# Deformable-sampling stage: denser band layout of the window weights, with window, copy and apply steps reworked to match

A Trainium2 kernel in raw Bass, reviewed for correctness before it was run.

## The reference

~~~python
import numpy as np
import jax
import jax.numpy as jnp
def _softmax(x, axis=-1):
    return jax.nn.softmax(x, axis=axis)
def _gelu(x):
    return jax.nn.gelu(x, approximate=True)
def _silu(x):
    return jax.nn.silu(x)
def _sigmoid(x):
    return jax.nn.sigmoid(x)
def _layernorm(x, axis=-1, eps=1e-05):
    m = jnp.mean(x, axis=axis, keepdims=True)
    v = jnp.var(x, axis=axis, keepdims=True)
    return (x - m) / jnp.sqrt(v + eps)
def _scatter_add(tgt, idx, src, axis=0):
    return tgt.at[idx].add(src)
def _segment_sum(src, seg, n):
    return jax.ops.segment_sum(src, seg, n)
kernel_name = 'mk_conv_preact_d2_conv_nchw256_r4_3fde74'
def setup_inputs(seed: int=0):
    np.random.seed(seed)
    _w = jnp.asarray
    def _rec_inputs():
        import jax
        import jax.numpy as jnp
        _gk = jax.random.key(seed)
        x = -0.0002091 + 1 * jax.random.normal(jax.random.fold_in(_gk, 1), (32, 64, 56, 56), jnp.float32)
        return x
    x = _rec_inputs()
    def _L0_conv_setup():
        import jax, jax.numpy as jnp
        import numpy as np
        from jax import lax
        EPS = 1e-05
        NEG_SLOPE = 0.01
        @jax.custom_vjp
        def bin_active(x):
            return jnp.sign(x)
        def _ba_fwd(x):
            return (jnp.sign(x), x)
        def _ba_bwd(x, g):
            scale = jnp.where((x >= 1.0) | (x <= -1.0), 0.01, 1.0)
            return (g * scale,)
        bin_active.defvjp(_ba_fwd, _ba_bwd)
        def channel_shuffle(x, groups=2):
            n, c, h, w = x.shape
            x = x.reshape(n, groups, c // groups, h, w)
            x = jnp.swapaxes(x, 1, 2)
            return x.reshape(n, c, h, w)
        def gconv3x3(x, w, stride=1, groups=2):
            return lax.conv_general_dilated(x, w, window_strides=(stride, stride), padding=((1, 1), (1, 1)), feature_group_count=groups, dimension_numbers=('NCHW', 'OIHW', 'NCHW'))
        def batchnorm_train(x, gamma, beta):
            mean = jnp.mean(x, axis=(0, 2, 3), keepdims=True)
            var = jnp.var(x, axis=(0, 2, 3), keepdims=True)
            xn = (x - mean) * lax.rsqrt(var + EPS)
            return xn * gamma[None, :, None, None] + beta[None, :, None, None]
        def leaky_relu(x):
            return jnp.where(x >= 0, x, NEG_SLOPE * x)
        key = jax.random.key(seed)
        ks = jax.random.split(key, 3)
        in_planes, planes = (64, 32)
        x = jax.random.normal(ks[0], (32, in_planes, 56, 56), dtype=jnp.float32)
        w1 = jax.random.normal(ks[1], (planes, in_planes // 2, 3, 3), dtype=jnp.float32) * 0.05
        w2 = jax.random.normal(ks[2], (planes, 2 * planes // 2, 3, 3), dtype=jnp.float32) * 0.05
        g1 = jnp.ones((planes,), jnp.float32)
        b1 = jnp.zeros((planes,), jnp.float32)
        g2 = jnp.ones((2 * planes,), jnp.float32)
        b2 = jnp.zeros((2 * planes,), jnp.float32)
        g3 = jnp.ones((planes,), jnp.float32)
        b3 = jnp.zeros((planes,), jnp.float32)
        return {'x': x, 'w1': w1, 'w2': w2, 'g1': g1, 'b1': b1, 'g2': g2, 'b2': b2, 'g3': g3, 'b3': b3}
    _L0_conv_all = _L0_conv_setup()
    _L0_conv_in = {k: v for k, v in _L0_conv_all.items() if k in ('w1', 'w2', 'g1', 'b1', 'g2', 'b2', 'g3', 'b3')}
    del _L0_conv_all
    def _L1_conv_setup():
        import jax, jax.numpy as jnp
        import numpy as np
        C = 64
        G = 8
        K = 9
        DWK = 3
        OFFSET_SCALE = 1.0
        N, H, W = (8, 16, 16)
        key = jax.random.key(seed)
        ks = jax.random.split(key, 6)
        def init(k, shape, fan):
            return jax.random.normal(k, shape, jnp.float32) * fan ** (-0.5)
        return {'x': jax.random.normal(ks[0], (N, C, H, W), jnp.float32), 'dw_w': init(ks[1], (C, 1, DWK, DWK), DWK * DWK), 'dw_b': jnp.zeros((C,), jnp.float32), 'om_w': init(ks[2], (G * K * 3, C), C) * 0.01, 'om_b': jnp.zeros((G * K * 3,), jnp.float32), 'vp_w': init(ks[3], (C, C), C), 'vp_b': jnp.zeros((C,), jnp.float32), 'op_w': init(ks[4], (C, C), C)}
    _L1_conv_all = _L1_conv_setup()
    _L1_conv_in = {k: v for k, v in _L1_conv_all.items() if k in ('dw_w', 'dw_b', 'om_w', 'om_b', 'vp_w', 'vp_b', 'op_w')}
    del _L1_conv_all
    return {'x': x, 'L0_conv_w1': _L0_conv_in['w1'], 'L0_conv_w2': _L0_conv_in['w2'], 'L0_conv_g1': _L0_conv_in['g1'], 'L0_conv_b1': _L0_conv_in['b1'], 'L0_conv_g2': _L0_conv_in['g2'], 'L0_conv_b2': _L0_conv_in['b2'], 'L0_conv_g3': _L0_conv_in['g3'], 'L0_conv_b3': _L0_conv_in['b3'], 'L1_conv_dw_w': _L1_conv_in['dw_w'], 'L1_conv_dw_b': _L1_conv_in['dw_b'], 'L1_conv_om_w': _L1_conv_in['om_w'], 'L1_conv_om_b': _L1_conv_in['om_b'], 'L1_conv_vp_w': _L1_conv_in['vp_w'], 'L1_conv_vp_b': _L1_conv_in['vp_b'], 'L1_conv_op_w': _L1_conv_in['op_w']}
def reference(x, L0_conv_w1, L0_conv_w2, L0_conv_g1, L0_conv_b1, L0_conv_g2, L0_conv_b2, L0_conv_g3, L0_conv_b3, L1_conv_dw_w, L1_conv_dw_b, L1_conv_om_w, L1_conv_om_b, L1_conv_vp_w, L1_conv_vp_b, L1_conv_op_w):
    import jax
    import jax.numpy as jnp
    def _L0_conv_ref(x, w1, w2, g1, b1, g2, b2, g3, b3):
        import jax, jax.numpy as jnp
        import numpy as np
        from jax import lax
        EPS = 1e-05
        NEG_SLOPE = 0.01
        @jax.custom_vjp
        def bin_active(x):
            return jnp.sign(x)
        def _ba_fwd(x):
            return (jnp.sign(x), x)
        def _ba_bwd(x, g):
            scale = jnp.where((x >= 1.0) | (x <= -1.0), 0.01, 1.0)
            return (g * scale,)
        bin_active.defvjp(_ba_fwd, _ba_bwd)
        def channel_shuffle(x, groups=2):
            n, c, h, w = x.shape
            x = x.reshape(n, groups, c // groups, h, w)
            x = jnp.swapaxes(x, 1, 2)
            return x.reshape(n, c, h, w)
        def gconv3x3(x, w, stride=1, groups=2):
            return lax.conv_general_dilated(x, w, window_strides=(stride, stride), padding=((1, 1), (1, 1)), feature_group_count=groups, dimension_numbers=('NCHW', 'OIHW', 'NCHW'))
        def batchnorm_train(x, gamma, beta):
            mean = jnp.mean(x, axis=(0, 2, 3), keepdims=True)
            var = jnp.var(x, axis=(0, 2, 3), keepdims=True)
            xn = (x - mean) * lax.rsqrt(var + EPS)
            return xn * gamma[None, :, None, None] + beta[None, :, None, None]
        def leaky_relu(x):
            return jnp.where(x >= 0, x, NEG_SLOPE * x)
        x = channel_shuffle(x, 2)
        xa, xb = jnp.split(x, 2, axis=1)
        x1 = bin_active(x)
        x1 = gconv3x3(x1, w1, stride=1, groups=2)
        x1 = leaky_relu(x1)
        x2 = batchnorm_train(x1, g1, b1)
        x3 = jnp.concatenate((x2 + xa, xb), axis=1)
        x3 = batchnorm_train(x3, g2, b2)
        x3 = channel_shuffle(x3, 2)
        x4 = bin_active(x3)
        x4 = gconv3x3(x4, w2, stride=1, groups=2)
        x4 = leaky_relu(x4)
        x4 = batchnorm_train(x4, g3, b3)
        x5a, x5b = jnp.split(x3, 2, axis=1)
        return jnp.concatenate((x4 + x5a, x5b), axis=1)
    def _L1_conv_ref(x, dw_w, dw_b, om_w, om_b, vp_w, vp_b, op_w):
        import jax, jax.numpy as jnp
        import numpy as np
        C = 64
        G = 8
        K = 9
        DWK = 3
        OFFSET_SCALE = 1.0
        N, H, W = (8, 16, 16)
        n, c, h, w = x.shape
        cg = c // G
        L = h * w
        xf = x.transpose(0, 2, 3, 1).reshape(n, L, c)
        value = (xf @ vp_w.T + vp_b).reshape(n, L, G, cg)
        om_in = jax.lax.conv_general_dilated(x, dw_w, (1, 1), 'SAME', feature_group_count=c, dimension_numbers=('NCHW', 'OIHW', 'NCHW')) + dw_b[None, :, None, None]
        om = om_in.transpose(0, 2, 3, 1).reshape(n, L, c) @ om_w.T + om_b
        om = om.reshape(n, h, w, G, K * 3)
        off = om[..., :2 * K].reshape(n, h, w, G, K, 2) * OFFSET_SCALE
        mask = om[..., 2 * K:]
        d = jnp.arange(-1, 2, dtype=jnp.float32)
        dy, dx = jnp.meshgrid(d, d, indexing='ij')
        base = jnp.stack([dy.ravel(), dx.ravel()], -1)
        py = jnp.arange(h, dtype=jnp.float32).reshape(1, h, 1, 1, 1) + base[:, 0].reshape(1, 1, 1, 1, K) + off[..., 0]
        px = jnp.arange(w, dtype=jnp.float32).reshape(1, 1, w, 1, 1) + base[:, 1].reshape(1, 1, 1, 1, K) + off[..., 1]
        y0 = jnp.floor(py)
        x0 = jnp.floor(px)
        ty = py - y0
        tx = px - x0
        y0i = y0.astype(jnp.int32)
        x0i = x0.astype(jnp.int32)
        def gather(yi, xi, wgt):
            valid = (yi >= 0) & (yi < h) & (xi >= 0) & (xi < w)
            idx = jnp.clip(yi, 0, h - 1) * w + jnp.clip(xi, 0, w - 1)
            idx = idx.transpose(0, 1, 2, 4, 3).reshape(n, L * K, G)[..., None]
            g = jnp.take_along_axis(value, idx, axis=1)
            g = g.reshape(n, h, w, K, G, cg).transpose(0, 1, 2, 4, 3, 5)
            return g * (wgt * valid)[..., None]
        sampled = gather(y0i, x0i, (1 - ty) * (1 - tx)) + gather(y0i, x0i + 1, (1 - ty) * tx) + gather(y0i + 1, x0i, ty * (1 - tx)) + gather(y0i + 1, x0i + 1, ty * tx)
        out = jnp.einsum('nhwgk,nhwgkc->nhwgc', mask, sampled)
        out = out.reshape(n, L, c) @ op_w.T
        return out.reshape(n, h, w, c).transpose(0, 3, 1, 2)
    def _gn(v, G=32, eps=1e-05):
        B_, C_, H_, W_ = v.shape
        g = v.reshape(B_, G, C_ // G, H_, W_)
        m = jnp.mean(g, axis=(2, 3, 4), keepdims=True)
        s = jnp.var(g, axis=(2, 3, 4), keepdims=True)
        return ((g - m) / jnp.sqrt(s + eps)).reshape(v.shape)
    def _ln_c(v, eps=1e-06):
        m = jnp.mean(v, axis=1, keepdims=True)
        s = jnp.var(v, axis=1, keepdims=True)
        return (v - m) / jnp.sqrt(s + eps)
    def _ln_t(v, eps=1e-05):
        m = jnp.mean(v, axis=-1, keepdims=True)
        s = jnp.var(v, axis=-1, keepdims=True)
        return (v - m) / jnp.sqrt(s + eps)
    def _to_tokens(v):
        B_, C_, H_, W_ = v.shape
        return v.reshape(B_, C_, H_ * W_).transpose(0, 2, 1)
    def _from_tokens(t, like):
        B_, C_, H_, W_ = like.shape
        return t.transpose(0, 2, 1).reshape(B_, C_, H_, W_)
    x = x + _L0_conv_ref(_gn(x), L0_conv_w1, L0_conv_w2, L0_conv_g1, L0_conv_b1, L0_conv_g2, L0_conv_b2, L0_conv_g3, L0_conv_b3)
    x = x + _L1_conv_ref(_gn(x), L1_conv_dw_w, L1_conv_dw_b, L1_conv_om_w, L1_conv_om_b, L1_conv_vp_w, L1_conv_vp_b, L1_conv_op_w)
    return x
_drawn_inputs = setup_inputs
def setup_inputs(seed=0):
    import zlib
    import numpy as np
    out = dict(_drawn_inputs(seed))
    spreads = {'L0_conv_g1': (1.0, 0.2),
     'L0_conv_b1': (0.0, 0.8),
     'L0_conv_g2': (1.0, 0.2),
     'L0_conv_b2': (0.0, 0.1),
     'L0_conv_g3': (1.0, 0.2),
     'L0_conv_b3': (0.0, 0.1),
     'L1_conv_dw_b': (0.0, 0.8),
     'L1_conv_om_b': (0.0, 0.1),
     'L1_conv_vp_b': (0.0, 0.637)}
    factors = {'L1_conv_dw_w': 3.491, 'L1_conv_om_w': 3.482}
    for name, (base, spread) in spreads.items():
        noise = np.random.default_rng([zlib.crc32(name.encode()), seed]).standard_normal(out[name].shape)
        drawn = base * np.exp(spread * noise) if base else spread * noise
        out[name] = jnp.asarray(drawn.astype(out[name].dtype))
    for name, factor in factors.items():
        out[name] = (out[name] * factor).astype(out[name].dtype)
    return out
~~~

## The kernel before

This version passed the check below.

Parts that the change does not touch are left out, as marked.

~~~python
from contextlib import ExitStack
import numpy as np
import concourse.bass as bass
from concourse import mybir
f32 = mybir.dt.float32
i32 = mybir.dt.int32
bf16 = mybir.dt.bfloat16
ALU = mybir.AluOpType
ACT = mybir.ActivationFunctionType
AX = mybir.AxisListType
H = W = 56
HW = H * W
C = 64
CO = 32
S = 2
HH = H // 2
HALF = HH * W
TAPS = 9
PARTS = 3
CR = 7
NCH = HH // CR
CN = CR * W
PW = W + 2
NXB = 4
EPS = 1e-5
SLOPE = 0.01
BN_F = 6
G = 8
GK = G * TAPS
OMC = 3 * GK
LANES = 128
BR = 4
NT = H // BR
TN = BR * W
PIECES = 4
PIECE = HW // PIECES
BN3 = 448
BNP = PIECE // 2
BANK = 512
XL = 64
GS = 4
CT = 5
RT = 5
RP = RT + 1
WP = 172
PC = 2 * BR * RP * 2
BAND = CT * PC
PX = 4
SEEN = (PX + CT - 1) * PC
LINE = GS * SEEN + PC
QB = 36
QC = 64
VSLOT = 7
TP = 2 * W
TILES = HW // TP
VP = W + 5
W3 = OMC + 3 * C + TAPS + 1
G1, B1, G2A, G2B, B2A, B2B, G3, B3 = range(8)
def wait(eng, sem, value):
    if not isinstance(value, int) or value > 0:
        eng.wait_ge(sem, value)
class Kept:
    def __init__(self, nc, ctx, x, x3_d, l2_d, con3, wts3, omb, vpb, pairs):
        def sb(name, shape, dt=f32):
            return ctx.enter_context(nc.sbuf_tensor(name, shape, dt))
        def sem(name):
            return ctx.enter_context(nc.semaphore(name))
        N = NT * pairs
        self.con3, self.wts3, self.omb_d, self.vpb = con3, wts3, omb, vpb
        self.x, self.x3_d, self.l2_d = x, x3_d, l2_d
        self.cst = sb("cst", [128, 2, 128])
        self.wts = sb("wts", [128, W3])
        self.ombt = sb("ombt", [LANES, OMC])
        self.vbt = sb("vbt", [LANES, 2, C])
        self.smat = sb("smat", [128, CT, 128])
        self.y = sb("y", [128, 2, HW])
        self.x3h = sb("x3h", [128, 2, PIECE])
        self.l2h = sb("l2h", [128, 2, PIECE])
        self.xp = sb("xp", [128, PW * PW + 8])
        self.omin = sb("omin", [128, 2, BR, XL])
        self.vbd = sb("vbd", [128, S, 2, VSLOT, GS, G, BR * 2])
        self.eps = sb("eps3", [128, 2])
        self.minus1 = sb("minus1", [LANES, 1])
        self.far = sb("far", [LANES, N])
        self.con_in, self.cleared, self.shifts = map(sem, ("con3_in", "cleared3", "shifts"))
        self.xl_in = [sem("xl_in0"), sem("xl_in1")]
    def load_constants(self, sp):
        sp.dma_start(self.cst[:, :, :], self.con3).then_inc(self.con_in, 16)
        sp.dma_start(self.wts[:, :], self.wts3).then_inc(self.con_in, 16)
        sp.dma_start(self.ombt[:, :], self.omb_d).then_inc(self.con_in, 16)
        for k in range(2):
            sp.dma_start(self.vbt[:, k, :], self.vpb).then_inc(self.con_in, 16)
# ... lines 93 to 102 left out
    def make_shifts(self, dve):
        dve.memset(self.smat[:, :, :], 0.0).then_inc(self.shifts, 1)
        dve.wait_ge(self.con_in, 5 * 16)
        dve.wait_ge(self.shifts, 1)
# ... lines 107 to 113 left out
    def load_piece(self, sp, q, k):
        at = slice(PIECE * k, PIECE * (k + 1))
        sp.dma_start(self.y[:, bass.ts(q % 2, 1), at].rearrange("p a f -> p (a f)"),
                     self.x.rearrange("(q s) c f -> q (s c) f", s=S)[bass.ts(q, 1), :, at].rearrange("a p f -> (a p) f")).then_inc(self.xl_in[k % 2], 16)
        sp.dma_start(self.x3h[:, k % 2, :],
                     self.x3_d.rearrange("(q s) c f -> q (s c) f", s=S)[bass.ts(q, 1), :, at].rearrange("a p f -> (a p) f")).then_inc(self.xl_in[k % 2], 16)
        for s in range(S):
            sp.dma_start(self.l2h[64 * s:64 * s + CO, k % 2, :],
                         self.l2_d[bass.ts(q, 1), CO * s:CO * (s + 1), at].rearrange("a c f -> (a c) f")).then_inc(self.xl_in[k % 2], 16)
def l0_passes(nc, x, w1t, w2t, par, con, l1_d, l2_d, x3_d, ab3, kept, pairs):
    ctx = ExitStack()
    with ctx:
        def sb(name, shape, dt=f32):
            return ctx.enter_context(nc.sbuf_tensor(name, shape, dt))
        def sem(name):
            return ctx.enter_context(nc.semaphore(name))
# ... lines 130 to 155 left out
        cv = [ctx.enter_context(nc.psum_tensor(f"cv{c}", [128, 512], f32)) for c in range(NCH)]
        ps = ctx.enter_context(nc.psum_tensor("ps", [128, 512], f32))
        NX = 4 * 16
# ... lines 159 to 168 left out
        def x_of(p, t):
            return xt[:, buf(p), t, :].rearrange("p a f -> p (a f)")
        def rows(ap):
            return ap.rearrange("p (r w) -> p r w", w=W)
        def settle(eng):
# ... lines 174 to 189 left out
        def conv_chunk(pe, layer, u, c, done):
            for k in range(TAPS):
                for j in range(PARTS):
                    for h in range(2):
                        r = HH * h + CR * c + k // 3
                        mm = pe.matmul(cv[c][64 * h:64 * h + 64, 0:CN], wb[:, layer, j, k, :],
                                       cin[:, u, r:r + CR, k % 3:k % 3 + W],
                                       start=(k == 0 and j == 0), stop=(k == TAPS - 1 and j == PARTS - 1))
            mm.then_inc(done, 1)
        def evacuate(act, u, c, conv, conv_at, done):
            act.wait_ge(conv, conv_at)
# ... lines 201 to 242 left out
        with nc.Block() as block:
# ... lines 244 to 277 left out
            def _(dve):
# ... lines 279 to 304 left out
                def leaky(p, u):
                    dve.wait_ge(evac_ok, NCH * (p + 1))
                    dve.scalar_tensor_tensor(out=lt[:, u, :], in0=lt[:, u, :], scalar=SLOPE, in1=lt[:, u, :],
                                             op0=ALU.mult, op1=ALU.max).then_inc(leaky_ok, 1)
                def moments(p, u):
                    dve.wait_ge(leaky_ok, p + 1)
# ... lines 311 to 318 left out
                    dve.wait_ge(cross_ok, p + 1)
                    dve.tensor_copy(st_x[:, bass.ts(p, 1)], cross[:, u:u + 1]).then_inc(used_ok, 1)
                    dve.wait_ge(used_ok, p + 1)
                def step(p, i, u, groups, stats):
# ... lines 323 to 374 left out
            def _(pe):
                def groups(p):
                    pe.wait_ge(rhs_ok, p + 1)
                    wait(pe, var_ok, p)
                    pe.matmul(ps[:, 0:4], avg[:, 0, :], rhs[:, :, :], start=True, stop=True).then_inc(grp_ok, 1)
                def step(p, i, u, last):
                    pe.wait_ge(sign_ok, p + 1)
# ... lines 382 to 395 left out
        ML, EL, MA, MB, EA, EB, ELA = range(7)
        AV = 8
        V1, COV, V2A, V2B, R1, R2A, R2B, SCA, SCB, A1, T0, T1, KA, KB, ALPHA = range(16, 31)
        with nc.Block() as block:
# ... lines 400 to 460 left out
            def _(pe):
                pe.wait_ge(fold, 4 + 8 + 3 + 3)
                pe.matmul(ps[:, 0:7], avg[:, 1, :], sc[:, 0:7], start=True, stop=True).then_inc(avg_ok, 1)
            @block.gpsimd
            def _(pool):
# ... lines 466 to 480 left out
        NL = 2 * 16
        with nc.Block() as block:
# ... lines 483 to 523 left out
            def _(dve):
                def x3a(p, i, u):
                    wait(dve, sign2_ok, p - 1)
                    dve.tensor_copy(af[:, u, :], aff[:, bass.ts(p, 1), :].rearrange("p a k -> p (a k)")).then_inc(af_ok, 1)
                    dve.wait_ge(x_in2[u], NX * i + NX)
                    dve.wait_ge(af_ok, p + 1)
# ... lines 530 to 532 left out
                def leaky(p, i, u):
                    dve.wait_ge(evac2_ok, NCH * (p + 1))
                    dve.scalar_tensor_tensor(out=lt[:, u, :], in0=lt[:, u, :], scalar=SLOPE, in1=lt[:, u, :],
                                             op0=ALU.mult, op1=ALU.max).then_inc(leaky2_ok, 1)
                    dve.wait_ge(leaky2_ok, p + 1)
                    for c in range(NCH):
# ... lines 539 to 595 left out
        with nc.Block() as block:
            @block.vector
            def _(dve):
# ... lines 599 to 613 left out
                then(dve.tensor_copy(ab3[:, :], ps[:, 0:2]))
            @block.tensor
            def _(pe):
                pe.wait_ge(fold3, 4)
                pe.matmul(ps[:, 0:2], avg[:, 1, :], sc[:, M3:E3 + 1], start=True, stop=True).then_inc(avg3_ok, 1)
                pe.wait_ge(fold3, 9)
                pe.matmul(ps[:, 0:2], avg[:, 2, :], sc[:, A3:K3 + 1], start=True, stop=True).then_inc(avg3_ok, 1)
            @block.gpsimd
            def _(pool):
                pool.wait_ge(var3_ok, 1)
                pool.tensor_scalar(sc[:, R3:R3 + 1], sc[:, V3:V3 + 1], EPS, None, ALU.add).then_inc(eps3_ok, 1)
                pool.wait_ge(eps3_ok, 1)
                pool.tensor_tensor(sc[:, R3:R3 + 1], sc[:, R3:R3 + 1], half[:, 0:1], ALU.pow).then_inc(rstd3_ok, 1)
def l1_pass(nc, ab3, flag, kept, w_d, v_d, out, pairs):
    ctx = ExitStack()
    with ctx:
        def sb(name, shape, dt=f32):
            return ctx.enter_context(nc.sbuf_tensor(name, shape, dt))
        def sem(name):
            return ctx.enter_context(nc.semaphore(name))
        def pm(name, cols):
            return ctx.enter_context(nc.psum_tensor(name, [128, cols], f32))
        N = NT * pairs
        cst, wts, ombt, vbt, smat, y, x3h = (
            kept.cst, kept.wts, kept.ombt, kept.vbt, kept.smat, kept.y, kept.x3h)
        l2h, xp, omin, vbd, eps, minus1, far = (
            kept.l2h, kept.xp, kept.omin, kept.vbd, kept.eps, kept.minus1, kept.far)
        dwt = sb("dwt", [128, 2, TAPS, TN])
        oms = sb("oms", [LANES, 2, 3 * TAPS, BR * G])
        ht = sb("ht", [LANES, 2, 3, 2 * TAPS, BR * G])
        pr = sb("pr", [LANES, 2, 11, 3, 3, BR * G])
        wst = sb("wst", [LANES, GS, BAND])
        abuf = sb("abuf", [128, S, QC * PC])
        vsb = sb("vsb", [LANES, 2, GS, G, BR * 2])
        accs = sb("accs", [128, 2, TN])
        bn3 = sb("bn3", [128, 2 * PIECES, BN_F])
        mv3 = sb("mv3", [128, 2])
        rh3 = sb("rh3", [128, 2])
        g3 = sb("g3", [128, 4])
        spare = sb("spare3", [128, 1])
        om_p = pm("om_p", 2 * BANK)
        win_p = pm("win_p", 2 * BANK)
        acc_p = pm("acc_p", BANK)
        misc = pm("misc", BANK)
        mh_p = pm("mh_p", 2 * BANK)
        mh = mh_p[:, 0:3 * TAPS * BR * G].rearrange("p (a w z) -> p a w z", a=3, w=TAPS)
        image = xp[:, 0:PW * PW].rearrange("p (r w) -> p r w", w=PW)
        omw = wts[:, 0:OMC]
        vpw = wts[:, OMC:OMC + C]
        dww = wts[:, OMC + 3 * C:OMC + 3 * C + TAPS]
        dwb = wts[:, OMC + 3 * C + TAPS:W3]
        band_clear, lines_in = sem("band_clear"), sem("lines_in")
        xl_in = kept.xl_in
        b3_ok, y_ok, bn3_ok, mv3_ok, sq3_ok, rh3_ok, neg3_ok, sq4_ok, vr3_ok, ep3_ok, rs3_ok, nb3_ok, xp_ok = map(sem, (
# ... lines 668 to 677 left out
        a_in, v_out = ([sem(f"{n}{u}") for u in range(2)] for n in ("a_in", "v_out"))
        vb_in = [sem(f"vb_in{u}") for u in range(VSLOT)]
        out_ok = [sem(f"out_ok{k}") for k in range(PIECES)]
        ENDS = [(PIECE * (k + 1) - 1) // TN for k in range(PIECES)]
        LAG = 5
        LOAD_AT = {3: (1, 2), 6: (1, 3), 10: (2, 0), 13: (2, 1)}
        HALVES = 2 * PIECES
        SUM_AT = {0: (0,), 1: (1,), 2: (2,), 3: (3,), 5: (4,), 6: (5,), 7: (6, 7)}
        STATS_AT, GROUPS_AT = 7, 8
        NORM_ROWS = H // 4
        STORE_AT = {9: (0, 0), 12: (0, 1), 2: (1, 2), 5: (1, 3)}
        READS = (32 // PX, 24 // PX)
# ... lines 690 to 699 left out
        with nc.Block() as block:
            @block.sync
            def _(sp):
# ... lines 703 to 708 left out
                def store_piece(q, k):
# ... lines 710 to 712 left out
                    sp.dma_start(out.rearrange("(q s) c f -> q (s c) f", s=S)[bass.ts(q, 1), :, at].rearrange("a p f -> (a p) f"),
                                 y[:, bass.ts(q % 2, 1), at].rearrange("p a f -> p (a f)")).then_inc(out_ok[k], 16)
                def read_weights(i, j, half):
                    D = (NT * i + j) // 2
# ... lines 717 to 719 left out
                    for m in range(READS[half]):
                        seen = bass.AP(lines.tensor, lines.offset + (32 * half + PX * m) * LINE,
                                       [[SEEN, GS * PX], [XL * LINE, S], [1, SEEN]])
                        at = (QB * half + PX * m) * PC
                        sp.dma_start(abuf[GS * PX * m:GS * PX * (m + 1), :, at:at + SEEN], seen).then_inc(a_in[half], 16)
                def write_values(i, j):
                    u = j % 2
                    sp.wait_ge(misc_ok, NT * i + j + 2)
                    sp.sem_inc(passed)
                    wait(sp, vb_in[(j - 2) % VSLOT], 4 * 16 * (2 * i + (j - 2) // VSLOT + 1))
                    sp.dma_start(v_d[u, :].rearrange("(l z) -> l z", l=LANES), vsb[:, u, :, :, :].rearrange("l g c z -> l (g c z)")).then_inc(v_out[u], 16)
                def read_values(i, j):
                    u = j % 2
                    sp.wait_ge(v_out[u], 16 * (turn(i, j) + 1))
                    sp.sem_inc(passed)
                    if NT * i + j >= VSLOT:
                        sp.wait_ge(amat_ok, 2 * ((NT * i + j - VSLOT + 1) // 2) + 2)
                    rows = v_d[u, :]
                    for g in range(GS):
                        src = bass.AP(rows.tensor, rows.offset + BR * 2 * G * g, [[BR * C, 32], [32 * BR * C, 2 * S], [1, BR * 2 * G]])
                        to = vbd[g:g + 125:4, :, :, j % VSLOT, g, :, :].rearrange("p s b c z -> p (s b) (c z)")
                        sp.dma_start(to, src).then_inc(vb_in[j % VSLOT], 16)
                def step(i, j, first, last):
                    read_values(i, j)
# ... lines 744 to 760 left out
                for u in range(2):
                    sp.dma_start(w_d[u, :].rearrange("(l z) -> l z", z=LINE), abuf[:, 0, 0:LINE]).then_inc(lines_in, 16)
                write_values(0, 0)
                for k in range(2):
# ... lines 765 to 775 left out
            def _(dve):
# ... lines 777 to 797 left out
                    dve.tensor_tensor(rh3[:, 1:2], rh3[:, 1:2], mv3[:, 1:2], ALU.add).then_inc(rh3_ok, 1)
                def group_stats(q):
                    dve.tensor_scalar(g3[:, 0:1], misc[:, 480:481], -1.0, None, ALU.mult).then_inc(neg3_ok, 1)
                    dve.wait_ge(neg3_ok, q + 1)
                    dve.tensor_tensor(g3[:, 1:2], misc[:, 480:481], g3[:, 0:1], ALU.mult).then_inc(sq4_ok, 1)
                    dve.wait_ge(sq4_ok, q + 1)
                    dve.tensor_tensor(g3[:, 1:2], g3[:, 1:2], misc[:, 481:482], ALU.add).then_inc(vr3_ok, 1)
                    return dve.tensor_copy(spare[:, :], cst[:, 0, 0:1])
                def copy_values(i, j):
                    u = j % 2
                    wait(dve, v_out[u], 16 * turn(i, j))
                    for h in range(2):
                        at = TN + 2 * C * h
                        ins = dve.tensor_tensor(
                            vsb[:, u, :, :, 4 * h:4 * h + 4].rearrange("p g c a -> p a g c"),
                            misc[:, at:at + 2 * C].rearrange("p (a g c) -> p a g c", g=GS, c=G),
                            vbt[:, :, :].rearrange("p k (b g c) -> p (k b) g c", g=GS, c=G), ALU.add)
                    return ins
                def copy_om(i, j):
                    dve.wait_ge(om_ready, NT * i + j + 1)
                    dve.tensor_tensor(
                        oms[:, j % 2, :, :].rearrange("q w (b k g) -> q (w b) k g", b=2, g=GS),
                        om_p[:, :].rearrange("q (k z) -> q k z", k=BR)[:, :, 0:OMC].rearrange("q k (v g) -> q v k g", g=GS),
                        ombt[:, :].rearrange("q (v g) -> q v g", g=GS).unsqueeze(2).broadcast_to([LANES, 6 * TAPS, BR, GS]),
                        ALU.add).then_inc(om_ok, 1)
                def mask_hats(i, j):
                    wait(dve, pr_ok, 3 * (NT * i + j))
                    dve.wait_ge(hat_ok, NT * i + j + 1)
                    dve.tensor_tensor(mh[:, :, :, :],
                                      oms[:, j % 2, 2 * TAPS:3 * TAPS, :].unsqueeze(1).broadcast_to([LANES, 3, TAPS, BR * G]),
                                      ht[:, j % 2, :, 0:TAPS, :], ALU.mult).then_inc(mh_ok, 1)
                def products(i, j):
                    t = NT * i + j
                    wait(dve, win_ok, t - 1)
                    dve.wait_ge(mh_ok, t + 1)
                    for a, slots in ((1, slice(3, 0, -1)), (0, slice(4, 9, 2)), (2, slice(10, None, -5))):
                        dve.tensor_tensor(
                            pr[:, j % 2, slots, :, :, :].rearrange("p k e x z -> p e k (x z)"),
                            mh[:, a, :, :].rearrange("p (k x) z -> p k (x z)", k=3).unsqueeze(1).broadcast_to([LANES, 3, 3, 3 * BR * G]),
                            ht[:, j % 2, :, TAPS:2 * TAPS, :].rearrange("p e (k x) z -> p e k (x z)", k=3), ALU.mult).then_inc(pr_ok, 1)
                def add_output(i, j):
                    yt = y[:, bass.ts(i % 2, 1), TN * j:TN * (j + 1)].rearrange("p a f -> p (a f)")
                    return dve.tensor_tensor(yt, yt, misc[:, 0:TN], ALU.add)
                def read_misc(p, group=None, value=None, output=None):
                    dve.wait_ge(misc_ready, p + 1)
# ... lines 843 to 884 left out
            def _(pool):
# ... lines 886 to 905 left out
                def merge(i, j):
                    t = NT * i + j
                    rows = lambda at: pr[:, j % 2, at, :, :, :].rearrange("p k e x z -> p k (e x z)")
                    pool.wait_ge(pr_ok, 3 * t + 2)
                    pool.tensor_tensor(rows(slice(2, 4)), rows(slice(2, 4)), rows(slice(8, 5, -2)), ALU.add).then_inc(mg1_ok, 1)
                    pool.wait_ge(pr_ok, 3 * t + 3)
                    pool.wait_ge(mg1_ok, t + 1)
                    pool.tensor_tensor(rows(slice(1, 3)), rows(slice(1, 3)), rows(slice(5, 11, 5)), ALU.add).then_inc(mg_ok, 1)
                def step(i, j, first, last):
                    n = near(i, j, 1, first, last)
# ... lines 916 to 922 left out
                pool.memset(wst[:, :, :], 0.0)
                pool.memset(abuf[:, :, :], 0.0).then_inc(band_clear, 1)
                deviation(0)
                for j in range(4):
# ... lines 927 to 936 left out
            def _(act):
                def normalise(q, m):
                    act.wait_ge(nb3_ok, q + 1)
                    rows = slice(NORM_ROWS * m, NORM_ROWS * (m + 1))
                    act.activation(image[:, 1 + NORM_ROWS * m:1 + NORM_ROWS * (m + 1), 1:1 + W],
                                   y[:, bass.ts(q % 2, 1), :].rearrange("p a (r w) -> p (a r) w", w=W)[:, rows, :],
                                   ACT.Identity, scale=g3[:, 2:3], bias=g3[:, 3:4]).then_inc(xp_ok, 1)
                def taps(i, j):
                    for m in range(4):
                        if norm_needed(j) == m and (j == 0 or norm_needed(j - 1) < m):
                            normalise(i, m)
                    wait(act, dw_ok, NT * i + j - 1)
                    act.wait_ge(xp_ok, 4 * i + norm_needed(j) + 1)
                    for k in range(TAPS):
                        r = BR * j + k // 3
                        ins = act.activation(dwt[:, j % 2, k, :].rearrange("p (r w) -> p r w", w=W),
                                             image[:, r:r + BR, k % 3:k % 3 + W],
                                             ACT.Identity, scale=dww[:, k:k + 1], bias=dwb if k == TAPS - 1 else 0.0)
                    ins.then_inc(tap_ok, 1)
                def hats(i, j):
                    t, u = NT * i + j, j % 2
                    off = oms[:, u, 0:2 * TAPS, :]
                    wait(act, pr_ok, 3 * (t - 1))
                    act.wait_ge(om_ok, t + 1)
                    act.activation(ht[:, u, 1, :, :], off, ACT.Abs).then_inc(abs_ok, 1)
                    act.activation(ht[:, u, 2, :, :], off, ACT.Relu)
                    act.wait_ge(abs_ok, t + 1)
                    act.activation(ht[:, u, 0, :, :], ht[:, u, 1, :, :], ACT.Relu, bias=minus1[:, :], accum_out=far[:, bass.ts(t, 1)]).then_inc(far_ok, 1)
                    act.activation(ht[:, u, 1, :, :], ht[:, u, 1, :, :], ACT.Identity, scale=-1.0, bias=1.0)
                    act.wait_ge(far_ok, t + 1)
                    act.activation(ht[:, u, 0, :, :], off, ACT.Relu, scale=-1.0).then_inc(hat_ok, 1)
                def copy_weights(i, j):
                    t, u = NT * i + j, j % 2
                    if u == 0:
                        wait(act, w_out, 16 * (t // 2))
                    act.wait_ge(win_ok, t + 1)
                    for k in range(BR):
                        to = 2 * BR * (2 - 2 * (k % 2)) + BR * u + k
                        cells = wst[:, 0, to:to + 1]
                        ins = act.activation(
                            bass.AP(cells.tensor, cells.offset, [cells.ap[0], [PC, CT], [2 * BR, 2 * RT], [BAND, GS]]),
                            win_p[:, 0:CT * WP].rearrange("p (e z) -> p e z", e=CT)[:, :, 0:RT * BR * G].rearrange(
                                "p e (m k g) -> p e m k g", k=BR, g=GS)[:, :, :, k, :],
                            ACT.Copy)
                    ins.then_inc(wst_ok, 1)
                def write_weights(i, j):
                    t = NT * i + j
                    D = t // 2
                    act.wait_ge(wst_ok, t + 1)
                    for half in range(2):
                        wait(act, a_in[half], 16 * READS[half] * (D - 1))
                    lines = w_d[D % 2, :].rearrange("(l z) -> l z", z=LINE)[:, 0:GS * SEEN].rearrange("l (g q) -> l g q", q=SEEN)
                    act.dma_start(lines[:, :, 0:BAND], wst[:, :, :]).then_inc(w_out, 16)
                def copy_acc(i, j):
                    D = (NT * i + j) // 2
                    if D > 0:
                        act.wait_ge(misc_ready, 2 * D + LAG + 3)
                    act.wait_ge(amat_ok, 2 * (D + 1))
                    act.activation(accs[:, :, :].rearrange("p u (k r w) -> p (u k) r w", r=2, w=W),
                                   acc_p[:, 0:2 * TN].rearrange("p (t w r) -> p t r w", t=BR, r=2), ACT.Copy).then_inc(accs_ok, 1)
                def step(i, j, first, last):
                    n = near(i, j, 2, first, last)
                    if n:
                        hats(*n)
                    n = near(i, j, -LAG, first, last)
                    if n and j % 2:
                        copy_acc(*n)
                    copy_weights(i, j)
# ... lines 1005 to 1020 left out
            def _(pe):
# ... lines 1022 to 1033 left out
                def project(i, j):
# ... lines 1035 to 1040 left out
                    return mm
                def offsets_and_misc(p, group=None, value=None, output=None, offset=None):
                    wait(pe, misc_ok, p)
                    if value:
# ... lines 1045 to 1050 left out
                    for k in range(BR):
                        for s in range(S):
                            if value:
                                mm = value_row(*value, k, s)
                                if k == BR - 1 and s == S - 1 and (output or group is not None):
                                    mm.then_inc(rows_ok, 1)
                        for s in range(S):
                            if offset:
                                om = offset_row(*offset, k, s)
                    if offset:
                        om.then_inc(om_ready, 1)
                    if value and (output or group is not None):
                        pe.wait_ge(rows_ok, NT * value[0] + value[1] - LAG - 1)
                    if output:
                        mm = project(*output)
                    if group is not None:
                        mm = groups(group)
                    mm.then_inc(misc_ready, 1)
                def offsets(i, j):
                    t = NT * i + j
                    pe.wait_ge(dw_ok, t + 1)
                    wait(pe, om_ok, t)
                    pe.sem_inc(carried)
                    for k in range(BR):
                        for s in range(S):
                            om = offset_row(i, j, k, s)
                    om.then_inc(om_ready, 1)
                def windows(i, j):
                    t = NT * i + j
                    wait(pe, wst_ok, t)
                    pe.wait_ge(mg_ok, t + 1)
                    for e in range(CT):
                        terms = [(a, b) for a in range(3) for b in range(3) if 2 - (a + b - 2) == e]
                        to = WP * e
                        for n, (a, b) in enumerate(terms):
                            mm = pe.matmul(win_p[:, to:to + 160], smat[:, e, :],
                                           pr[:, j % 2, 0:RT, a, b, :],
                                           start=n == 0, stop=n == len(terms) - 1)
                    mm.then_inc(win_ok, 1)
                def apply(i, j, half):
                    D, y0 = (NT * i + j) // 2, BR * j
                    pe.wait_ge(a_in[half], 16 * READS[half] * (D + 1))
                    if half == 0:
                        for b in range(j + 1 if j else 0, min(j + 3, NT)):
                            pe.wait_ge(vb_in[b % VSLOT], 4 * 16 * (2 * i + b // VSLOT + 1))
                        wait(pe, accs_ok, D)
                    qb, K, x0, x1 = ((0, 128, 0, 34), (1, 96, 30, W))[half]
                    rows = range(max(0, y0 - 2), min(H, y0 + 2 * BR + 2))
                    for yq in rows:
                        t0, t1 = max(0, yq - y0 - 2) // 2, min(2 * BR - 1, yq - y0 + 2) // 2
                        for s in range(S):
                            for b in range(2):
                                seen = abuf[0:K, s, :]
                                at = (QB * qb + x0 - 32 * qb + 2) * PC + 4 * BR * (y0 + 2 * t0 - yq + 3) + 2 * BR * b + 2 * t0
                                mov = bass.AP(seen.tensor, seen.offset + at, [seen.ap[0], [8 * BR + 2, t1 - t0 + 1], [PC, x1 - x0], [1, 2]])
                                mm = pe.matmul(
                                    acc_p[32 * (2 * s + b):32 * (2 * s + b) + 32, 0:2 * TN].rearrange("p (t w r) -> p t w r", t=BR, r=2)[:, t0:t1 + 1, x0:x1, :],
                                    vbd[0:K, 1 - s, qb, yq // BR % VSLOT, :, :, 2 * (yq % BR) + b].rearrange("p g c -> p (g c)"),
                                    mov, start=yq == rows[0] and qb == 0, stop=yq == rows[-1] and qb == 1,
                                    skip_group_check=True)
                    mm.then_inc(amat_ok, 1)
                def step(i, j, first, last):
                    n = near(i, j, -5 if j % 2 else -4, first, last)
                    if n:
                        apply(*n, j % 2)
                    windows(i, j)
                    offsets_and_misc(phase(i, j), i + 1 if j == GROUPS_AT and not last else None,
                                     near(i, j, 2, first, last), near(i, j, -LAG, first, last), near(i, j, 3, first, last))
                offsets_and_misc(0, group=0)
                for j in range(2):
                    offsets_and_misc(j + 1, value=(0, j))
                for j in range(3):
                    offsets(0, j)
                for i in range(pairs):
                    for j in range(NT):
                        step(i, j, i == 0, i == pairs - 1)
                for j in range(LAG):
                    if j < 4:
                        apply(pairs - 1, NT - 4 + j // 2 * 2, j % 2)
                    offsets_and_misc(N + j + 3, output=(pairs - 1, NT + j - LAG))
        flag_far(nc, far, flag, misc)
def flag_far(nc, far, flag, total_p):
    with ExitStack() as ctx:
        total = ctx.enter_context(nc.sbuf_tensor("far_total", [LANES, 2], f32))
        summed, joined, flagged = (ctx.enter_context(nc.semaphore(n)) for n in ("far_summed", "far_joined", "far_flagged"))
        with nc.Block() as block:
            @block.vector
            def _(dve):
# ... lines 1139 to 1142 left out
                dve.wait_ge(flagged, 1)
            @block.tensor
            def _(pe):
                pe.wait_ge(summed, 1)
                pe.matmul(total_p[0:1, 0:1], total[:, 0:1], total[:, 1:2], start=True, stop=True).then_inc(joined, 1)
def general_pass(nc, x, x3_d, l2_d, ab3, flag, con3, wts3, omb, vpb, places, vpad, out, samples):
    with ExitStack() as ctx:
        def sb(name, shape, dt=f32):
            return ctx.enter_context(nc.sbuf_tensor(name, shape, dt))
        def sem(name):
            return ctx.enter_context(nc.semaphore(name))
# ... lines 1154 to 1187 left out
        ps = [ctx.enter_context(nc.psum_tensor(f"g_ps{k}", [128, BANK], f32)) for k in range(4)]
# ... lines 1189 to 1208 left out
        PRE = 2 + 4 + 3 + TAPS
        TILE = 15
        with nc.Block() as block:
            @block.sync
            def _(sp):
                far = sp.value_load(flag[0:1, 0:1], min_val=0, max_val=1)
                with sp.If(far > 0):
                    for to, fr in ((cst[:, :, :], con3), (wts[:, :], wts3), (ombt[:, :], omb[0:TP, :]),
                                   (vbt[:, :], vpb[0:TP, :])):
                        sp.dma_start(to, fr).then_inc(con_in, 16)
                    sp.dma_start(plc[:, :, :], places).then_inc(out_ok, 16)
                    sp.wait_ge(zeroed, 1)
# ... lines 1221 to 1243 left out
            def _(dve):
# ... lines 1245 to 1281 left out
                def tile(T, t):
                    then, used = chain(dve, tile_ok, TILE * T)
                    tt, ts = dve.tensor_tensor, dve.tensor_scalar
                    ts(stage[:, 1, :].rearrange("p (a f) -> p a f", a=1),
                       omin[:, :].rearrange("p (a f) -> p a f", f=TP)[:, bass.ts(t, 1), :], 1.0, None, ALU.mult).then_inc(ost_ok, 1)
                    dve.wait_ge(om_ready, T + 1)
                    then(tt(oms[:, :], om_p[0:TP, 0:OMC], ombt[:, :], ALU.add))
# ... lines 1289 to 1336 left out
            def _(pool):
                far = pool.value_load(flag[0:1, 0:1], min_val=0, max_val=1)
                with pool.If(far > 0):
                    with pool.Fori(0, samples) as n:
# ... lines 1341 to 1347 left out
                        with pool.Fori(0, TILES) as t:
                            pool.wait_ge(idx_ok, TILES * n + t + 1)
                            pool.sem_inc(carrier)
                            for k in range(GK):
                                for c in range(4):
                                    pool.indirect_dma_start(out=got[:, c, k, :], out_offset=None, in_=vpad,
                                                            in_offset=bass.IndirectOffsetOnAxis(ap=idx[:, c, k:k + 1], axis=0)).then_inc(got_in, 16)
                            pool.wait_ge(got_in, 16 * 4 * GK)
                            pool.sem_inc(got_ok)
                            pool.inc_swdge_sem([got_in], [16 * 4 * GK], mode="sub")
            @block.tensor
            def _(pe):
                far = pe.value_load(flag[0:1, 0:1], min_val=0, max_val=1)
                with pe.If(far > 0):
                    with pe.Fori(0, samples) as n:
                        pe.wait_ge(rh_ok, n + 1)
                        pe.matmul(st_p[:, 0:2], cst[0:C, 0, :], rh[:, :], start=True, stop=True).then_inc(st_ok, 1)
                        with pe.Fori(0, TILES) as t:
                            pe.wait_ge(vst_ok, TILES * n + t + 1)
                            pe.matmul(v_p[0:TP, 0:C], stage[:, 0, :], vpw, start=True, stop=True).then_inc(v_ready, 1)
                        with pe.Fori(0, TILES) as t:
                            T = TILES * n + t
                            pe.wait_ge(ost_ok, T + 1)
                            pe.matmul(om_p[0:TP, 0:OMC], stage[:, 1, :], omw, start=True, stop=True).then_inc(om_ready, 1)
                            pe.wait_ge(acc_ok, T + 1)
                            pe.matmul(o_p[0:C, 0:TP], acc[:, :], cst[0:TP, 1, 0:TP], start=True, stop=True).then_inc(t_ready, 1)
                            pe.wait_ge(t_ok, T + 1)
                            pe.matmul(st_p[:, 0:TP], opw, acct[:, :], start=True, stop=True).then_inc(o_ready, 1)
def program(nc, x, w1t, w2t, par, con, con3, wts3, omb, vpb, places, out):
    samples = x.shape[0]
    pairs = samples // S
    l1_d = nc.dram_tensor("l1_scratch", [pairs, 128, HALF], f32).ap()
    l2_d = nc.dram_tensor("l2_scratch", [pairs, S * CO, HW], f32).ap()
    x3_d = nc.dram_tensor("x3_scratch", [samples, C, HW], f32).ap()
    w_d = nc.dram_tensor("weight_scratch", [2, LANES * LINE], f32).ap()
    v_d = nc.dram_tensor("rows_scratch", [2, LANES * BR * C], f32).ap()
    vpad = nc.dram_tensor("value_scratch", [G * VP * VP, C // G], f32).ap()
    with nc.sbuf_tensor("ab3", [128, 2], f32) as ab3, nc.sbuf_tensor("flag", [1, 1], i32) as flag:
# ... lines 1386 to 1391 left out
def kernel(x, L0_conv_w1, L0_conv_w2, L0_conv_g1, L0_conv_b1, L0_conv_g2, L0_conv_b2, L0_conv_g3, L0_conv_b3,
# ... lines 1393 to 1428 left out
    arrays = dict(
# ... lines 1430 to 1433 left out
        omb=np.tile(om_b[None], (LANES, 1)), vpb=np.tile(L1_conv_vp_b[None], (LANES, 1)), places=places)
    nc = bacc.Bacc("TRN2", target_bir_lowering=False, num_devices=1)
    args = []
    for name in arrays:
        arrays[name] = np.ascontiguousarray(arrays[name])
        args.append(nc.dram_tensor(name, arrays[name].shape, mybir.dt.from_np(arrays[name].dtype), kind="ExternalInput").ap())
    out = nc.dram_tensor("out", (samples, C, HW), f32, kind="ExternalOutput").ap()
# ... lines 1441 to 1444 left out
~~~

## The change

The change removes the padding row from each column of the banded weight matrix, so a column takes 80 words instead of 96 and the scratch lines, DMAs and `abuf` shrink. Even output rows are stored one 16-word row later than the odd ones, as before; their last row now lies in space the odd rows of the next column leave free. Offsets are reordered to group-major, window results pack densely, and two activations copy them instead of four. `apply` now splits each input row into an odd leading row, whole pairs and an even trailing row, so only the output rows from `k0` to `k1` are multiplied.

~~~diff
--- before.py
+++ after.py
@@ -40,14 +40,13 @@
 XL = 64
 GS = 4
 CT = 5
 RT = 5
-RP = RT + 1
-WP = 172
-PC = 2 * BR * RP * 2
-BAND = CT * PC
+RW = 4 * BR
+PC = RT * RW
+BAND = CT * PC + RW
 PX = 4
-SEEN = (PX + CT - 1) * PC
+SEEN = (PX - 1) * PC + BAND
 LINE = GS * SEEN + PC
 QB = 36
 QC = 64
 VSLOT = 7
@@ -642,9 +641,9 @@
         oms = sb("oms", [LANES, 2, 3 * TAPS, BR * G])
         ht = sb("ht", [LANES, 2, 3, 2 * TAPS, BR * G])
         pr = sb("pr", [LANES, 2, 11, 3, 3, BR * G])
         wst = sb("wst", [LANES, GS, BAND])
-        abuf = sb("abuf", [128, S, QC * PC])
+        abuf = sb("abuf", [128, S, QC * PC + RW])
         vsb = sb("vsb", [LANES, 2, GS, G, BR * 2])
         accs = sb("accs", [128, 2, TN])
         bn3 = sb("bn3", [128, 2 * PIECES, BN_F])
         mv3 = sb("mv3", [128, 2])
@@ -815,11 +814,11 @@
                     return ins
                 def copy_om(i, j):
                     dve.wait_ge(om_ready, NT * i + j + 1)
                     dve.tensor_tensor(
-                        oms[:, j % 2, :, :].rearrange("q w (b k g) -> q (w b) k g", b=2, g=GS),
-                        om_p[:, :].rearrange("q (k z) -> q k z", k=BR)[:, :, 0:OMC].rearrange("q k (v g) -> q v k g", g=GS),
-                        ombt[:, :].rearrange("q (v g) -> q v g", g=GS).unsqueeze(2).broadcast_to([LANES, 6 * TAPS, BR, GS]),
+                        oms[:, j % 2, :, :].rearrange("q w (g k) -> q (w g) k", k=BR),
+                        om_p[:, :].rearrange("q (k z) -> q z k", k=BR)[:, 0:OMC, :],
+                        ombt[:, :].unsqueeze(2).broadcast_to([LANES, OMC, BR]),
                         ALU.add).then_inc(om_ok, 1)
                 def mask_hats(i, j):
                     wait(dve, pr_ok, 3 * (NT * i + j))
                     dve.wait_ge(hat_ok, NT * i + j + 1)
@@ -969,15 +968,14 @@
                     t, u = NT * i + j, j % 2
                     if u == 0:
                         wait(act, w_out, 16 * (t // 2))
                     act.wait_ge(win_ok, t + 1)
-                    for k in range(BR):
-                        to = 2 * BR * (2 - 2 * (k % 2)) + BR * u + k
+                    for r in range(2):
+                        to = RW * (1 - r) + BR * u + r
                         cells = wst[:, 0, to:to + 1]
                         ins = act.activation(
-                            bass.AP(cells.tensor, cells.offset, [cells.ap[0], [PC, CT], [2 * BR, 2 * RT], [BAND, GS]]),
-                            win_p[:, 0:CT * WP].rearrange("p (e z) -> p e z", e=CT)[:, :, 0:RT * BR * G].rearrange(
-                                "p e (m k g) -> p e m k g", k=BR, g=GS)[:, :, :, k, :],
+                            bass.AP(cells.tensor, cells.offset, [cells.ap[0], [2 * BR, 2 * CT * RT], [BAND, GS], [2, 2]]),
+                            win_p[:, 0:CT * RT * BR * G].rearrange("p (m g k r) -> p r m g k", g=GS, k=2, r=2)[:, r],
                             ACT.Copy)
                     ins.then_inc(wst_ok, 1)
                 def write_weights(i, j):
                     t = NT * i + j
@@ -1080,13 +1078,14 @@
                     wait(pe, wst_ok, t)
                     pe.wait_ge(mg_ok, t + 1)
                     for e in range(CT):
                         terms = [(a, b) for a in range(3) for b in range(3) if 2 - (a + b - 2) == e]
-                        to = WP * e
+                        cuts = (0, 1, RT) if e == 3 else (0, RT)
                         for n, (a, b) in enumerate(terms):
-                            mm = pe.matmul(win_p[:, to:to + 160], smat[:, e, :],
-                                           pr[:, j % 2, 0:RT, a, b, :],
-                                           start=n == 0, stop=n == len(terms) - 1)
+                            for m0, m1 in zip(cuts, cuts[1:]):
+                                mm = pe.matmul(win_p[:, BR * G * (RT * e + m0):BR * G * (RT * e + m1)], smat[:, e, :],
+                                               pr[:, j % 2, m0:m1, a, b, :],
+                                               start=n == 0, stop=n == len(terms) - 1)
                     mm.then_inc(win_ok, 1)
                 def apply(i, j, half):
                     D, y0 = (NT * i + j) // 2, BR * j
                     pe.wait_ge(a_in[half], 16 * READS[half] * (D + 1))
@@ -1096,19 +1095,24 @@
                         wait(pe, accs_ok, D)
                     qb, K, x0, x1 = ((0, 128, 0, 34), (1, 96, 30, W))[half]
                     rows = range(max(0, y0 - 2), min(H, y0 + 2 * BR + 2))
                     for yq in rows:
-                        t0, t1 = max(0, yq - y0 - 2) // 2, min(2 * BR - 1, yq - y0 + 2) // 2
-                        for s in range(S):
-                            for b in range(2):
-                                seen = abuf[0:K, s, :]
-                                at = (QB * qb + x0 - 32 * qb + 2) * PC + 4 * BR * (y0 + 2 * t0 - yq + 3) + 2 * BR * b + 2 * t0
-                                mov = bass.AP(seen.tensor, seen.offset + at, [seen.ap[0], [8 * BR + 2, t1 - t0 + 1], [PC, x1 - x0], [1, 2]])
-                                mm = pe.matmul(
-                                    acc_p[32 * (2 * s + b):32 * (2 * s + b) + 32, 0:2 * TN].rearrange("p (t w r) -> p t w r", t=BR, r=2)[:, t0:t1 + 1, x0:x1, :],
-                                    vbd[0:K, 1 - s, qb, yq // BR % VSLOT, :, :, 2 * (yq % BR) + b].rearrange("p g c -> p (g c)"),
-                                    mov, start=yq == rows[0] and qb == 0, stop=yq == rows[-1] and qb == 1,
-                                    skip_group_check=True)
+                        k0, k1 = max(0, yq - y0 - 2), min(2 * BR - 1, yq - y0 + 2)
+                        t0, t1 = (k0 + 1) // 2, (k1 + 1) // 2
+                        for ka, n, r in (((k0, 1, 1),) if k0 % 2 else ()) + (((2 * t0, t1 - t0, 2),) if t1 > t0 else ()) + (
+                                ((k1, 1, 1),) if k1 % 2 == 0 else ()):
+                            for s in range(S):
+                                for b in range(2):
+                                    seen = abuf[0:K, s, :]
+                                    row = y0 + ka - yq + 3 - ka % 2
+                                    at = (QB * qb + x0 - 32 * qb + 2) * PC + RW * row + 2 * BR * b + ka
+                                    mov = bass.AP(seen.tensor, seen.offset + at, [seen.ap[0], [2 * RW + 2, n], [PC, x1 - x0], [1, r]])
+                                    mm = pe.matmul(
+                                        acc_p[32 * (2 * s + b):32 * (2 * s + b) + 32, 0:2 * TN].rearrange("p (t w r) -> p t w r", t=BR, r=2)[
+                                            :, ka // 2:ka // 2 + n, x0:x1, ka % 2:ka % 2 + r],
+                                        vbd[0:K, 1 - s, qb, yq // BR % VSLOT, :, :, 2 * (yq % BR) + b].rearrange("p g c -> p (g c)"),
+                                        mov, start=yq == rows[0] and qb == 0, stop=yq == rows[-1] and qb == 1,
+                                        skip_group_check=True)
                     mm.then_inc(amat_ok, 1)
                 def step(i, j, first, last):
                     n = near(i, j, -5 if j % 2 else -4, first, last)
                     if n:
~~~

## The check

The check is the build for the chip, then a run in the instruction-level simulator with its race detector on. The run must end, and the outputs must be finite and agree with the reference within bounds. The ways it can end:

A. it passes
B. a data race: two accesses to the same memory (SBUF, PSUM or DRAM) that nothing orders, a PSUM bank conflict among them
C. a semaphore race: a wait that different increments can meet, or an increment or clear that is not ordered with a wait and can change what the wait sees
D. deadlock or hang: instructions wait on each other for ever, whether the build finds the cycle, the simulator stops, or the run times out
E. NaN or inf turns up in an output or on the way
F. wrong values: finite, but they differ from the reference by more than the check allows
G. a read of memory that was never written or still holds another tile's data, or an access out of bounds
H. the build refuses the kernel: no space, an operand or instruction that the hardware rules do not allow, or a check of the builder such as low-precision accumulation
I. the chip stops the program with an error

## The review, before the run

**Layout numbers.** `RW`=16, `PC`=80, `BAND`=416, `SEEN`=656, `LINE`=2704. `abuf` has 64·80+16 = 5136 words per sample.

**Checked and found safe**
- `copy_om`: channel order stays (w, group). `oms` becomes (g k), and `mask_hats`, `hats`, `products` and `merge` are elementwise over it.
- `windows`: e=3 covers columns 480..640 and is cut at 512. No matmul crosses a bank, and the two interleaved groups lie in different banks.
- `copy_weights`: 50·16 = 800 source words, all written. The highest target is 16+4+392+2 = 414 < 416. Cells no copy writes keep the memset zero.
- Scratch lines: `SEEN - BAND` = 240 = 3·`PC`, so the shifted reads pick up zeros. The initial fill of `LINE` words fits in `abuf`.
- `read_weights`: half 1 with m=5 ends at 56·80+656 = 5136, an exact fit.
- `apply` row formula: pairs use rows 1..4, the odd single row 0, the even single row 5. Each matches where `copy_weights` stored the weight.

**Border between the two halves of `abuf` (least trusted)**
- `QB` is still 36, so half 1 starts at word 36·80 = 2880. Its m=0 DMA writes partitions 0..15, words 2880..3535.
- Half 0 reads `abuf[0:K, s, :]` with K=128 and x up to 33. For the even trailing row, `row` = 5 (yq = y0+k1-2).
- The last column is then at 35·80 + 16·5 + 8b + ka = 2880 + 8b + ka. That lies inside the words the half 1 DMA writes, in partitions 0..15.
- Previously the largest address was 35·96+95 = 3455, below 36·96 = 3456, so the halves were disjoint.
- The even cells there are always zero, so the value survives. The accesses still overlap.
- Half 0 waits for `a_in[half]` with half=0, `vb_in` and `accs_ok`. None of these says that the half 1 DMA has landed.
- In the other direction, half 1 of D needed only `apply(D-1, 1)` to be finished. The exact wait in `read_weights` is not shown. The schedule applies half 0 at lag 4 and half 1 at lag 5, so loading half 1 during the half 0 apply is the natural overlap.
- Unless that hidden wait covers `apply(D, 0)`, a DMA write and a PE read of the same bytes are unordered.
- The reverse overlap is harmless. Half 0's extra 16 words land on partitions 112..127, and half 1 reads only 96.

**Accumulation start in `apply`**
- `start=yq == rows[0] and qb == 0` now sits inside the loop over runs.
- For y0 ≥ 8 the first input row gives k0=k1=0, so one run and one start per quadrant.
- For y0=0, yq=0 gives k0=0 and k1=2. The runs are (0,1,2) and then (2,1,1), both with `start=True` in the same bank and quadrant.
- The Trainium skill's "PSUM — Partial Sum Buffer" page says a starting matmul clears the written bits of the whole bank on its quadrants. The kernel already relies on this, since one start opens the whole of `acc_p`.
- The second start clears the bits of output rows 0 and 1. At yq=1 the matmul overwrites them, and the contribution of input row 0 is lost for x 0..33.
- This is a finite wrong value once per sample. It would fail the comparison if the run got that far.

**Order of failure.** The race detector acts during the run and the comparison comes after it, so the overlap should be reported first. The main doubt is the hidden wait.

Numerics are otherwise unchanged, no semaphore count changes, and each `apply` still increments `amat_ok` once.

Chances: A 3%, B 62%, C 1%, D 1%, E 1%, F 29%, G 1%, H 2%, I 0%.
Forecast: B

## The result

The version failed with a data race.

~~~text
RaceCondition: Single-core race (core 0)
READ(abuf) without proper synchronization with prior op WRITE(abuf) that updates a_in1 to 16, but this READ only waited on a_in1 >= 0. The prior op is SDMA packets on HWDGE queue of SP (qSPDynamicHW) engines 0,1,2,3,4,5,6,7,8,9,10,11,12,13,14,15 (#330 on engine 0).
Prior Instruction I-4244 :  SP DMACopy wait:S[w_out]>=16 out=[dt.float32@abuf_set+2880:[[10272, 16], [5136, 2], [1, 656]]] in=[dt.float32@weight_scratch_set+86528:[[656, 16], [173056, 2], [1, 656]]] queue=qSPDynamicHW mode=Copy oob_is_err=True cce_op=AluOpType.bypass single_packet=False ant_dge_precooked=True  update:S[a_in1]+=16
Current Instruction I-17569 :  PE Matmult out=[dt.float32@acc_p_set+112:[[512, 32], [2, 34]]] in=[dt.float32@abuf_set+242:[[10272, 128], [80, 34]], dt.float32@vbd_set+3584:[[7168, 128], [8, 32]]] start_tensor_calc=True stop_tensor_calc=False tile_size=(128, 32) tile_position=(0, 0) 
~~~

## The repair

A later version passed the same check. Against the failing version:

~~~diff
--- before.py
+++ after.py
@@ -41,20 +41,20 @@
 GS = 4
 CT = 5
 RT = 5
 RW = 4 * BR
 PC = RT * RW
 BAND = CT * PC + RW
 PX = 4
 SEEN = (PX - 1) * PC + BAND
 LINE = GS * SEEN + PC
-QB = 36
-QC = 64
+QB = 37
+QC = 65
 VSLOT = 7
 TP = 2 * W
 TILES = HW // TP
 VP = W + 5
 W3 = OMC + 3 * C + TAPS + 1
 G1, B1, G2A, G2B, B2A, B2B, G3, B3 = range(8)
 def wait(eng, sem, value):
     if not isinstance(value, int) or value > 0:
         eng.wait_ge(sem, value)
~~~

## Why

The fault is an overlap at the border between the two halves of `abuf`. The change packs the columns tighter with `PC = RT * RW` = 80 words (16 × 5) and, as before, stores even output rows one row later than the odd ones, with `to = RW * (1 - r) + BR * u + r`. A column's sixth row therefore lies in the first 16 words of the next column. `QB = 36`, the first column of half 1, was not moved to leave room for that spill.

Before the change a column was 96 words and held all six rows itself. Half 0 read columns 2 to 35, so its last word was at most 35·96+95 = 3455, below 36·96 = 3456. Now the even trailing row has `row` = 5, and its last column starts at 35·80+16·5 = 2880. That is also 36·80, the first word of half 1.

The message can be counted out. The write is at `abuf_set+2880`, on 16 partitions and 656 words, and raises `a_in1` to 16. Its source offset 86528 is 32·2704, which is `half` 1, m=0. It is the first half 1 load, so D=0.

The read has output offset 112, which is t=1 and r=0, so `ka` = 2. The output starts at partition 0, so s=0 and b=0. The output pattern has no pair dimension, so this is a single even row, the trailing run: `k1` = yq−y0+2 = 2 and yq = y0. With `start_tensor_calc=True`, `yq` is also the first row, max(0, y0−2), so y0 = 0 and yq = 0.

Then `row` = 0+2−0+3 = 5 and `at` = 2·80+16·5+2 = 242, as printed. Thirty-four columns of step 80 end at 242+33·80 = 2882, inside the written words 2880 to 3535 on partitions 0 to 15. The run before it in the same row, with `ka` = 0, starts at 208 and ends at 208+2640+1 = 2849, so it does not reach the border. The reported matmul is thus the first in `apply` code order that does.

Half 0 waits for `a_in[half]` with half 0, for `vb_in`, and from D=1 on for `accs_ok`. Nothing makes it wait for `a_in[1]`, and the tool says so: the read "only waited on a_in1 >= 0". Once the two regions touch, the DMA and the matmul are unordered.

The repair changes two constants. `QB = 37` moves half 1 to word 2960. Half 0 reads at most 2880+8+6 = 2894, and its own last DMA ends at word 2895, so the two halves no longer share a word.

`QC = 65` only makes room for the shift. The last half 1 DMA now ends at 57·80+656 = 5216, which is 65·80+16; with `QC = 64` it would run past 5136. Both `read_weights` and `apply` take the base from `QB`, so they move together.

For the overlap this is a cure: the shared bytes are gone and no wait had to be added. The spill words that half 0 still reads lie in `abuf`, which `pool.memset(abuf[:, :, :], 0.0)` clears.

One matter stays open. For y0=0, yq=0 gives two runs with `start=True` in each quadrant, and the reported matmul is the second of them. The repair leaves this and passes. The evidence does not settle whether the simulator treats the second start differently from the written-bits rule on the Trainium skill's "PSUM — Partial Sum Buffer" page, or whether the bound hides the loss. By that rule a chip would lose what half 0 adds from input row 0 to output rows 0 and 1 for x 0 to 33, so the repaired kernel's pass does not show that these lines are right.

## On a chip

By the code, wrong values from this overlap are not to be expected on a chip: `copy_weights` never writes the even words of a band's first row, so the half 1 DMA puts zeros over zeros in the words that the half 0 matmul reads. The Trainium skill's "SBUF — State Buffer" page says that DMA and engine accesses use separate ports and cannot contend; that does not order them, so words that were not zero could be read before or after the write. No chip run is shown, so this rests on the code. The two starts for y0=0 are a separate matter: by the written-bits rule they would give wrong values on a chip, in the repaired version too.

## The review in hindsight

The forecast and the cause were right. The deciding step was to compare the last address of half 0 with the first address of half 1: "The last column is then at 35·80 + 16·5 + 8b + ka = 2880 + 8b + ka." It was set beside the old figures, 3455 against 3456, and then beside the waits of half 0, none of which names `a_in[1]`. The remark that the even cells are always zero was also right and did not lead to dismissing the overlap.

One claim was too strong. On the two starts for y0=0 the review said "It would fail the comparison if the run got that far." The later version keeps those lines and passed. The two starts are real, as `start_tensor_calc=True` on the reported matmul shows, but that the check would notice the lost sum was assumed. The size of the loss against the bound, or how the simulator treats the second start, was not worked out. It is the one wrong-value fault the review names beside the 29% given to F.

## What to carry to other kernels

When a packed layout lets the last row of one column spill into the next, recompute the last word of every reader and the first word of every neighbouring region, including bases that the change leaves alone. When two regions of one buffer have their own semaphores, check whether they share a byte that one side writes, and if they do, look for a wait that orders the two accesses. Overlapped words that were always zero still counted as a race in the check here. Here, moving the base of the second region by one column and enlarging the buffer by the same amount removed the overlap without a wait. When one accumulating matmul is split into several runs, also check which runs carry `start=True` in each bank and quadrant.
